# A change to a kernel

A Trainium2 kernel in raw Bass. Each change is traced through the code before it is run; then its result is given, and at the end why.

## The inputs

From the reference program:

~~~python
kernel_name = 'mk_gnn_preln_d1_gnn_r8_615f7c'
~~~

The reference program's inputs, by name, type and shape:

~~~text
x: float32 [1250, 768]
src: int32 [20000]
dst: int32 [20000]
edge_type_34: int32 [20000]
L0_gnn_W_rel: float32 [34, 768, 768]
L0_gnn_W_root: float32 [768, 768]
L0_gnn_b_rgcn: float32 [768]
L0_gnn_W_gcn: float32 [768, 768]
L0_gnn_b_gcn: float32 [768]
~~~

## The kernel

This version passes the check below. Parts that the changes do not touch are left out, as marked.

~~~python
import concourse.bass as bass
from concourse import mybir
from contextlib import ExitStack
def relational_gnn_kernel(
    nc: bass.Bass,
    x: bass.AP,
    src: bass.AP,
    dst: bass.AP,
    edge_type: bass.AP,
    W_rel: bass.AP,
    W_root: bass.AP,
    b_rgcn: bass.AP,
# ... lines 13 to 15 left out
):
    f32, f32r, f16, i32 = mybir.dt.float32, mybir.dt.float32r, mybir.dt.float16, mybir.dt.int32
    ALU = mybir.AluOpType
    ACT = mybir.ActivationFunctionType
    AX = mybir.AxisListType
    P = 128
    N, D = x.shape
    E = src.shape[0]
    R = W_rel.shape[0]
    ND, NB = 125, 10
    WIDE = 112
    PARTS = ((0, WIDE), (WIDE, ND))
    EP, ET = 125, 160
# ... lines 29 to 31 left out
    KC = D // P
    HALF = D // 2
    BANK = 512
    G = R + NB
    MSG_TILES = (E + R * P) // P
    U = 6
    AGG_TILES = -(-((E + NB * (P - 1)) // P) // U) * U
    TW = 192
    assert MSG_TILES % 2 == 0 and max(MSG_TILES, AGG_TILES) < TW
    assert MSG_TILES * P + ET < 1 << 15
    LAYERS = R + 2
# ... lines 43 to 47 left out
    SURE_PAIRS = ET // 2
    assert 2 * SURE_PAIRS <= MSG_TILES and ET % 2 == 0 and (MSG_TILES - 2 * SURE_PAIRS) % NB == 0
    AGG_GROUPS = AGG_TILES // U
# ... lines 51 to 57 stand in the diff
        return ap.rearrange("(b d) f -> d b f", b=NB)
    def weights(ap):
        return ap.rearrange("(c p) n -> p c n", c=KC)
    with ExitStack() as ctx:
        def sb(name, shape, dt):
            return ctx.enter_context(nc.sbuf_tensor(name, shape, dt))
        def sem(name):
            return ctx.enter_context(nc.semaphore(name))
        ring_at = -(-nc.sbuf_base // 32) * 32
        sb("ring_memory", [P, 5 * WN], f32)
        free_at = [ring_at + 8 * WN]
        def placed(name, shape, dt, size):
            here = free_at[0]
            free_at[0] += -(-size // 32) * 32
            assert free_at[0] <= ring_at + 16 * WN
            return nc.alloc_sbuf_tensor_at(name, shape, dt, offset=here)
# ... lines 74 to 80 stand in the diff
        alo = [sb(f"a_lo{u}", [P, KC, P], f32r) for u in range(2)]
# ... lines 82 to 88 stand in the diff
        dinv = sb("dinv", [ND, NB], f32)
        degree = sb("degree_kept", [ND, NB], f32)
        ident = sb("identity", [P, P], f32)
        iota_i = sb("iota_i", [P, R * NB], i32)
        iota_f = sb("iota_f", [P, TW], f32)
        iota_h = sb("iota_h", [P, R * NB], f16)
        part_i = sb("part_i", [P, 1], i32)
        part_f = sb("part_f", [P, 1], f32)
        invbuf = [sb(f"invbuf{u}", [P, 1], f32) for u in range(2)]
        selector = [sb(f"selector{u}", [P, P], f32) for u in range(3)]
        psT = [ctx.enter_context(nc.psum_tensor(f"psT{u}", [P, 2 * BANK], f32)) for u in range(2)]
        psY = [ctx.enter_context(nc.psum_tensor(f"psY{u}", [P, 2 * BANK], f32)) for u in range(2)]
        def tview(u, m):
            return psT[u][:, 0:D].rearrange("p (c m) -> p c m", c=KC)[:, :, 0:m]
# ... lines 103 to 106 left out
        def agg_psum(n):
            bank = (psY[0], psY[1], psT[0])[n]
            return bank[0:ND, :].rearrange("p (h n) -> p h n", h=2)[:, :, 0:HALF]
        def halves(ap):
            return ap.rearrange("p (h n) -> p h n", h=2)
# ... lines 112 to 118 stand in the diff
        s_dp1, s_dist, s_hotd = sem("dst_numbers_ready"), sem("distances_ready"), sem("dst_in_block_onehots_ready")
        s_wload, s_whi, s_wlo = sem("w_loaded"), sem("w_hi_ready"), sem("w_lo_ready")
        s_dT, s_dhi, s_dlo = sem("dense_transposed"), sem("dense_hi"), sem("dense_lo")
        s_dprod, s_dev = sem("dense_product"), sem("dense_evacuated")
        s_sm_in, s_sm = sem("small_operand"), sem("small_product")
        s_hot, s_tab = sem("onehots_ready"), sem("onehots_used")
        s_hot2, s_tab2 = sem("dst_onehots_ready"), sem("dst_onehots_used")
        s_tables2 = sem("dst_tables_ready")
# ... lines 127 to 142 stand in the diff
        s_self = sem("start_sums_ready")
        prep = ctx.enter_context(ExitStack())
        def tmp(name, shape, dt):
            return prep.enter_context(nc.sbuf_tensor(name, shape, dt))
        edges_i = placed("edges_i", [EP, 3, ET], i32, 12 * ET)
        src_f, dst_f, rel_f, blk_f, dp1_f, cell_f = (
# ... lines 149 to 153 left out
        pos_f = placed("pos_f", [EP, 2, ET], f32, 8 * ET)
        pos_i = placed("pos_i", [EP, 2, ET], i32, 8 * ET)
        DEEP = COLS // 2
        distance = rows[1][0:EP, :].bitcast(f16)[:, 0:DEEP * P].rearrange("p (k n) -> p k n", k=DEEP)
# ... lines 158 to 164 stand in the diff
        savec = tmp("first_column", [EP, G], f32)
        tri = tmp("tri", [P, P], f32)
        ones = tmp("ones", [P, P], f32)
# ... lines 168 to 172 left out
        sums = tmp("small_products", [1, 2, TW + 2 + NB], f32)
        upto = tmp("blocks_up_to", [G, NB], f32)
        tri_t = tmp("tri_tiles", [G, G], f32)
        cmpt = tmp("starts_compared", [G, 2, TW], f32)
        rel_t = tmp("rel_of_tile", [P, TW], f32)
# ... lines 178 to 184 stand in the diff
        oh_m1 = [placed(f"oh_m1{u}", [EP, MSG_TILES], f32, 4 * MSG_TILES) for u in range(DEEP)]
# ... lines 186 to 195 stand in the diff
            return isinstance(j, int) and j == 0
        def every_pair(eng, pair, between=None):
            pair(0)
# ... lines 199 to 206 left out
        def layer_of(eng, t):
            word = eng.value_load(ctrl[0:1, LAYER, bass.ds(t, 1)], min_val=0, max_val=4 * R - 1)
            return word // 4, (word // 2) % 2, word % 2
        def tiles_done(eng):
            return eng.value_load(ctrl[0:1, TOTAL, 0:1], min_val=2 * SURE_PAIRS, max_val=MSG_TILES)
        def later_groups(eng, group):
            with eng.Fori(1, SURE_GROUPS) as j:
                group(j)
            total = dst_tiles_done(eng)
            with eng.Fori(SURE_GROUPS, AGG_GROUPS) as j:
                with eng.If(U * j < total):
                    group(j)
        def dst_tiles_done(eng):
            return eng.value_load(ctrl[0:1, TOTAL, 1:2], min_val=U * SURE_GROUPS, max_val=AGG_TILES)
        def tiles_to_end(eng, b):
            if b == NB - 1:
                return dst_tiles_done(eng)
            return eng.value_load(ctrl[0:1, END, b:b + 1], min_val=1, max_val=AGG_TILES)
        @block.sync
        def _(sp):
            for n, a in enumerate((src, dst, edge_type)):
                sp.dma_start(edges_i[:, n, :], a.rearrange("(p t) -> p t", p=EP)).then_inc(s_edges, 16)
            for lo, hi in PARTS:
                sp.dma_start(xt[lo:hi, :, :], nodes(x)[lo:hi, :, :]).then_inc(s_x, 16)
# ... lines 231 to 237 stand in the diff
                sp.dma_start(wraw[:, :, :],
                             W_rel[bass.ds(r, 1), :, :].rearrange("o (c p) n -> p (o c) n", c=KC)
                             ).then_inc(s_wload, 16)
# ... lines 241 to 259 stand in the diff
                    sp.dma_start(xw_dram[b * ND + lo:b * ND + hi, :], acc[lo:hi, b, :]).then_inc(s_xwst, 16)
            for b in range(NB):
                sp.wait_ge(s_fin, b + 1)
                for lo, hi in PARTS:
                    sp.dma_start(out[b * ND + lo:b * ND + hi, :], acc[lo:hi, b, :]).then_inc(s_out, 16)
            sp.wait_ge(s_out, 32 * NB)
        @block.gpsimd
        def _(pool):
            nc.gpsimd.iota(iota_i[:, :], [[1, R * NB]], base=0, channel_multiplier=0).then_inc(s_iota, 1)
            nc.gpsimd.iota(part_i[:, :], [[0, 1]], base=0, channel_multiplier=1).then_inc(s_iota, 1)
            nc.gpsimd.memset(selector[0][:, :], 0.0).then_inc(s_zero, 1)
            for n in range(2):
                cs = slice(n * KC // 2, (n + 1) * KC // 2)
# ... lines 273 to 282 stand in the diff
            pool.wait_ge(s_hst, 32 * NB)
            def gather_h(t, u):
                nc.gpsimd.indirect_dma_start(
                    rows[u][:, :], None, h_dram,
                    bass.IndirectOffsetOnAxis(idx_src[:, t:t + 1], 0)).then_inc(s_rows[u], 16)
            def gather_inverse(t, u):
# ... lines 289 to 339 stand in the diff
                for n in range(2):
                    cs = slice(n * KC // 2, (n + 1) * KC // 2)
                    nc.scalar.copy(dest(cs), wraw[:, cs, :]).then_inc(s_whi, 1)
            def distances(g):
                if not (isinstance(g, int) and g == 0):
                    act.wait_ge(s_hotd, g)
                for k in range(DEEP):
                    last = nc.scalar.activation(distance[:, k, :], iota_h[0:EP, 1:P + 1], ACT.Abs,
                                                bias=dp1_f[:, bass.ds(g * DEEP + k, 1)], scale=-1.0)
                last.then_inc(s_dist, 1)
            def in_block_onehots(g, half):
                act.wait_ge(s_dist, g + 1)
                nc.scalar.activation(oh_d[:, half, :, :], distance[:, :, :], ACT.Relu,
                                     bias=ones[0:EP, 0:1], scale=-1.0).then_inc(s_hotd, 1)
# ... lines 354 to 406 left out
            act.wait_ge(s_tab, ET)
            split_hi(lambda cs: wr[:, 1, 0, cs, :])
            act.wait_ge(s_ctrl, 1)
            def tile_hi(t, u):
                act.wait_ge(s_T, t + 1)
                nc.scalar.copy(ahi[u][:, :, :], tview(0, P)).then_inc(s_hi, 1)
            def split_next_hi(t, very_first):
                rel, slot, first = layer_of(act, t)
                with act.If(first == 1):
                    if not very_first:
# ... lines 417 to 438 stand in the diff
                act.dma_start(inv_dram.rearrange("(b d r) o -> d b (r o)", b=NB, r=R)[lo:hi, :, :],
                              inv[lo:hi, :, :]).then_inc(s_invst, 16)
# ... lines 441 to 447 stand in the diff
                nc.scalar.activation(halves(acc[:, b, :]), yview(b % 2, ND), ACT.Copy,
                                     scale=dinv[:, b:b + 1]).then_inc(s_xw, 1)
            for b in range(NB):
                act.wait_ge(s_dT, NB + b + 1)
                if b >= 2:
                    act.wait_ge(s_dprod, NB + b - 1)
                nc.scalar.copy(ahi[b % 2][:, :, 0:ND], tview(1, ND)).then_inc(s_dhi, 1)
                if b:
                    gcn_out(b - 1)
# ... lines 457 to 465 stand in the diff
            V = nc.vector
            def step(ins):
                chain[0] += 1
                ins.then_inc(s_dve, 1)
                dve.wait_ge(s_dve, chain[0])
# ... lines 471 to 475 left out
                step(V.tensor_tensor(y, root, t, ALU.mult))
            dve.wait_ge(s_iota, 2)
            V.tensor_copy(part_f[:, :], part_i[:, :])
# ... lines 479 to 486 stand in the diff
            V.tensor_scalar(mcol[:, 5:6], part_f[:, :], float(R), None, ALU.is_ge)
            step(V.tensor_scalar(ident[:, :], iota_f[:, 0:P], part_f[:, 0:1], None, ALU.is_equal))
            V.tensor_scalar(masks[:, 0, :], ones[0:G, :], mcol[0:G, 0:1], mcol[0:G, 1:2], ALU.mult, ALU.mult)
# ... lines 490 to 492 left out
            def split_lo(dest, layer2):
                for n in range(2):
                    cs = slice(n * KC // 2, (n + 1) * KC // 2)
                    dve.wait_ge(s_whi, layer2 + (n + 1))
                    if not isinstance(layer2, int):
                        dve.sem_inc(s_passed)
                    V.tensor_tensor(dest(1, cs), wraw[:, cs, :], dest(0, cs).bitcast(f32),
                                    ALU.subtract).then_inc(s_wlo, 1)
# ... lines 501 to 505 left out
            def node_block():
                step(V.tensor_scalar(pos_i[:, 0, :], dst_f[:, :], float(RECIPROCAL), None, ALU.mult))
                step(V.tensor_scalar(pos_i[:, 0, :], pos_i[:, 0, :], 20, None, ALU.arith_shift_right))
                step(V.tensor_copy(blk_f[:, :], pos_i[:, 0, :]))
                step(V.scalar_tensor_tensor(dp1_f[:, :], blk_f[:, :], -float(ND), dst_f[:, :],
# ... lines 511 to 517 stand in the diff
                dve.wait_ge(s_dhi, b + 1)
                u = b if isinstance(b, int) and b < EARLY else 0
                V.tensor_tensor(alo[u][:, :, 0:ND], tview(0, ND), ahi[u][:, :, 0:ND].bitcast(f32),
                                ALU.subtract).then_inc(s_dlo, 1)
# ... lines 522 to 527 left out
            def totals():
                part, width = hot, ET
                part3 = scan[:, :].rearrange("p (g t) -> p g t", g=G)
                while width % 2 == 0 and width > ET // 8:
# ... lines 532 to 534 left out
                    part = part3
# ... lines 536 to 592 left out
            step(V.tensor_scalar(pos_i[:, :, :], pos_f[:, :, :], -1.0, None, ALU.add))
            step(V.tensor_scalar(lo_i, pos_i[:, :, :], P - 1, None, ALU.bitwise_and))
# ... lines 595 to 608 stand in the diff
            V.tensor_scalar(cmpt[:, 1, :], iota_f[0:G, :], ncol[:, 3:4], None,
                            ALU.is_equal).then_inc(s_sm_in, 1)
            def onehots(c, u):
                def col(a):
# ... lines 613 to 616 left out
                V.tensor_scalar(oh_c[u][:, :], iota_h[0:EP, :], col(cell_f[:, :]), None,
                                ALU.is_equal).then_inc(s_hot, 1)
# ... lines 619 to 624 left out
            V.tensor_copy(sums[0:1, 1, :], psY[1][0:1, BANK:BANK + TW + 2 + NB]).then_inc(s_sums, 1)
            def dst_onehots(c, u):
# ... lines 627 to 633 stand in the diff
            def root_block(b, peeled):
                for i in range(COLS):
# ... lines 636 to 658 left out
            step(V.tensor_scalar(tots[0:1, 0:AGG_GROUPS], tots[0:1, 0:AGG_GROUPS], sums[0:1, 1, TW + 1:TW + 2],
                                 None, ALU.is_lt))
# ... lines 661 to 676 stand in the diff
                V.tensor_tensor(alo[u][:, :, :], tview(0, P), ahi[u][:, :, :].bitcast(f32),
                                ALU.subtract).then_inc(s_lo, 1)
# ... lines 679 to 682 left out
                             .rearrange("p o c n -> p (o c) n"), 2 * rel + 4)
            columns = [True]
# ... lines 685 to 747 stand in the diff
                                ALU.subtract).then_inc(s_dlo, 1)
                if b >= 2:
                    sums_start(b - 2)
# ... lines 751 to 757 stand in the diff
            def transpose_block(source, u):
                for c in range(KC):
                    last = nc.tensor.transpose(tview(u, ND)[:, c, :], source[:, c * P:(c + 1) * P],
                                               ident[0:ND, 0:ND])
                last.then_inc(s_dT, 1)
            def product(a, m, w_hi, w_lo, bank, hs=(0, 1)):
                for h in hs:
                    o = bank[0:m, h * BANK:h * BANK + HALF]
                    for c in range(KC):
                        hi, lo = ahi[a][:, c, 0:m], alo[a][:, c, 0:m]
                        mm(o, hi, w_hi(c, h), start=(c == 0), stop=False)
                        mm(o, hi, w_lo(c, h), start=False, stop=False)
                        last = mm(o, lo, w_hi(c, h), start=False, stop=(c == KC - 1))
                return last
# ... lines 772 to 808 left out
            def root_block(b, peeled):
# ... lines 810 to 812 left out
                for i in range(COLS):
# ... lines 814 to 820 left out
                    if i == 12:
                        product(0, ND, static_w(0, 0), static_w(0, 1), psY[0], (1,)).then_inc(s_dprod, 1)
            pe.wait_ge(s_dev, EARLY)
            root_block(EARLY, True)
            with pe.Fori(EARLY + 1, NB) as b:
# ... lines 826 to 850 stand in the diff
                    if columns[0]:
# ... lines 852 to 892 stand in the diff
def kernel(**inputs):
    import numpy as _np
# ... lines 895 to 903 left out
    for i, (shape, dtype) in enumerate(_OUTS):
# ... lines 905 to 910 left out
~~~

## The check

Each version is built for the chip and then run in the instruction-level simulator with its race detector on. The run must end, and the outputs must be finite and agree with the reference within bounds. A version can fail by a data race, a semaphore race, a deadlock, NaN or inf, wrong values, a read of memory that it has not written, or a refusal by the build. The simulator fills memory that was never written with NaN and refuses most reads of bytes that still belong to an earlier tile.

## Change 1, to the kernel above

~~~diff
--- before.py
+++ after.py
@@ -51,7 +51,7 @@
     SURE_GROUPS = -(-E // (U * P))
     LAYER, BLK, TOTAL, END = range(4)
     h_dram = nc.dram_tensor("h_rows", (N, D), f32, kind="Internal").ap()
-    msg_dram = nc.dram_tensor("message_rows", (MSG_TILES * P, D), f32, kind="Internal").ap()
+    sum_dram = nc.dram_tensor("node_sums", (N + P, D), f32, kind="Internal").ap()
     inv_dram = nc.dram_tensor("inverse_counts", (N * R, 1), f32, kind="Internal").ap()
     xw_dram = nc.dram_tensor("xw_rows", (N, D), f32, kind="Internal").ap()
     def nodes(ap):
@@ -74,7 +74,12 @@
         wr = nc.alloc_sbuf_tensor_at("w_ring", [P, 2, 2, KC, D], f32r, offset=ring_at)
         wraw = nc.alloc_sbuf_tensor_at("w_raw", [P, KC, D], f32, offset=ring_at + 16 * WN)
         rows6 = wraw
-        xt = sb("x_nodes", [ND, NB, D], f32)
+        xt_at = -(-nc.sbuf_base // 32) * 32
+        sb("x_memory", [P, NB * D], f32)
+        xt = nc.alloc_sbuf_tensor_at("x_nodes", [ND, NB, D], f32, offset=xt_at)
+        rhi, rlo = ([nc.alloc_sbuf_tensor_at(f"rows_{name}{u}", [P, D], f32r, offset=xt_at + 4 * D * (2 * u + n))
+                     for u in range(2)] for n, name in enumerate(("hi", "lo")))
+        xe = nc.alloc_sbuf_tensor_at("x_at_end", [ND, NB, D], f32, offset=ring_at)
         acc = sb("acc", [ND, NB, D], f32)
         rows = [sb(f"h_gathered{u}", [P, D], f32) for u in range(2)]
         ahi = [sb(f"a_hi{u}", [P, KC, P], f32r) for u in range(2)]
@@ -82,7 +87,23 @@
         ysb = [sb(f"y_out{u}", [P, D], f32) for u in range(2)]
         idx_src = sb("idx_src", [P, TW], i32)
         idx_cell = sb("idx_cell", [P, TW], i32)
-        idx_msg = sb("idx_msg", [P, TW], i32)
+        late_at = [xt_at + 16 * D]
+        def after_x(name, shape, dt, size):
+            here = late_at[0]
+            late_at[0] += -(-size // 32) * 32
+            assert late_at[0] <= xt_at + 4 * NB * D
+            return nc.alloc_sbuf_tensor_at(name, shape, dt, offset=here)
+        dst1, into, apart, again, repeated = (
+            after_x(name, [P, TW], f32, 4 * TW) for name in ("row_dst_plus_1", "row_dst", "spare_row_less_dst",
+                                                              "row_is_spare", "repeated"))
+        sum_row = [sb(f"sum_row{u}", [P, 1], i32) for u in range(2)]
+        same = [after_x(f"same_dst{u}", [P, P], f32r, 4 * P) for u in range(2)]
+        earlier = sb("earlier_rows", [P, P], f32)
+        diag = [sb(f"dst_diagonal{u}", [P, P], f16) for u in range(2)]
+        ident_h = sb("identity_h", [P, P], f16)
+        ones_h = sb("ones_h", [P, P], f16)
+        repeats = after_x("repeats", [P, P], f32, 4 * P)
+        spare_row = sb("spare_row", [P, 1], f32)
         idx_xw = sb("idx_xw", [P, TW], i32)
         dloc = sb("dst_local", [P, TW], f32)
         ctrl = sb("ctrl", [1, 4, TW], i32)
@@ -112,7 +133,7 @@
         s_edges, s_x, s_bias = sem("edges_loaded"), sem("x_loaded"), sem("bias_loaded")
         s_iota = sem("iota_made")
         s_dve = sem("vector_step")
-        s_zero, s_fill = sem("zero_rows_made"), sem("zero_rows_stored")
+        s_zero, s_spare = sem("zero_rows_made"), sem("spare_rows_stored")
         s_stats, s_std, s_norm = sem("stats_ready"), sem("std_ready"), sem("norm_ready")
         s_h, s_hst = sem("h_ready"), sem("h_stored")
         s_pos, s_sums, s_ctrl = sem("places_ready"), sem("small_products_copied"), sem("control_table_ready")
@@ -127,16 +148,19 @@
         s_inv, s_invst = sem("inverse_ready"), sem("inverse_stored")
         s_deg, s_sdeg = sem("degree_ready"), sem("sqrt_degree_ready")
         s_tables = sem("tables_ready")
-        s_xb, s_rb = sem("x_plus_bias"), sem("root_plus_bias")
+        s_rb = sem("root_plus_bias")
         s_rows = [sem(f"rows_gathered{u}") for u in range(2)]
         s_invg = [sem(f"inverse_gathered{u}") for u in range(2)]
         s_T, s_hi, s_lo = sem("tile_transposed"), sem("tile_hi"), sem("tile_lo")
         s_prod, s_evac = sem("tile_product"), sem("tile_evacuated")
-        s_yst = [sem(f"messages_stored{u}") for u in range(2)]
-        s_g6 = [[sem(f"agg{ph}_gathered{u}") for u in range(U)] for ph in range(2)]
-        s_sel = [sem(f"agg{ph}_selector") for ph in range(2)]
-        s_ap = [sem(f"agg{ph}_product") for ph in range(2)]
-        s_aa = [sem(f"agg{ph}_added") for ph in range(2)]
+        s_rhi, s_rlo = sem("rows_hi"), sem("rows_lo")
+        s_diag, s_bc, s_same = sem("dst_diagonal"), sem("dst_broadcast"), sem("same_dst_ready")
+        s_dup, s_again, s_sidx = sem("repeated_rows_counted"), sem("repeated_rows_known"), sem("sum_row_ready")
+        s_sc, s_rootst = [sem(f"messages_added{u}") for u in range(2)], sem("root_stored")
+        s_accl = [sem(f"sums_loaded{b}") for b in range(NB)]
+        s_xe, s_bg, s_xeb = sem("x_loaded_again"), sem("gcn_bias_loaded"), sem("x_plus_gcn_bias")
+        s_g6 = [sem(f"agg_gathered{u}") for u in range(U)]
+        s_sel, s_ap, s_aa = sem("agg_selector"), sem("agg_product"), sem("agg_added")
         s_passed = sem("waits_passed")
         s_xw, s_xwst = sem("xw_ready"), sem("xw_stored")
         s_fin, s_out = sem("out_ready"), sem("out_stored")
@@ -158,7 +182,7 @@
         lo_i = pos_f[:, :, :].bitcast(i32)
         lo_f = tmp("lo_f", [EP, 2, ET], f32)
         hi_f = tmp("hi_f", [EP, 2, ET], f32)
-        edge_v = tmp("edge_values", [EP, 3, ET], f32)
+        edge_v = tmp("edge_values", [EP, 2, ET], f32)
         tot = tmp("totals", [EP, G], f32)
         tots = tmp("totals_scan", [EP, G], f32)
         delta = tmp("delta", [EP, G], f32)
@@ -178,7 +202,7 @@
         stats = tmp("bn_stats", [ND, 2, 6], f32)
         mv = tmp("mean_var", [ND, NB, 2], f32)
         nrm = tmp("norm", [ND, 3, NB], f32)
-        brow, bgcn = ysb[0][0:ND, :], ysb[1][0:ND, :]
+        brow, bgcn = ysb[0][0:ND, :], rows[0][0:ND, :]
         free_at[0] = scan_at
         oh_d = placed("dst_onehots", [EP, 2, DEEP, P], f16, 4 * DEEP * P)
         oh_lo1 = [placed(f"oh_lo1{u}", [EP, P], f32, 4 * P) for u in range(DEEP)]
@@ -186,10 +210,10 @@
         oh_c = [placed(f"oh_c{u}", [EP, NB * R], f16, 2 * NB * R) for u in range(DEEP)]
         assert free_at[0] <= pos_at
         oh_lo2 = [tmp(f"oh_lo2{u}", [EP, P], f16) for u in range(2)]
-        oh_m2 = [tmp(f"oh_m2{u}", [EP, 3, AGG_TILES], f16) for u in range(2)]
-        word = tmp("table_words", [P, 5, TW], i32)
-        cnt = tmp("cell_counts", [ND, NB, R], f32)
-        inv = tmp("inverse", [ND, NB, R], f32)
+        oh_m2 = [tmp(f"oh_m2{u}", [EP, 2, AGG_TILES], f16) for u in range(2)]
+        word = after_x("table_words", [P, 3, TW], i32, 12 * TW)
+        cnt = after_x("cell_counts", [ND, NB, R], f32, 4 * NB * R)
+        inv = after_x("inverse", [ND, NB, R], f32, 4 * NB * R)
         deg = tmp("degree", [ND, 3, NB], f32)
         block = ctx.enter_context(nc.Block())
         def first_pair(j):
@@ -231,7 +255,6 @@
             sp.dma_start(wraw[:, :, :], weights(W_root)).then_inc(s_wload, 16)
             for lo, hi in PARTS:
                 sp.dma_start(brow[lo:hi, :], b_rgcn.partition_broadcast(hi - lo)).then_inc(s_bias, 16)
-                sp.dma_start(bgcn[lo:hi, :], b_gcn.partition_broadcast(hi - lo)).then_inc(s_bias, 16)
             def load_relation(r):
                 sp.wait_ge(s_wlo, 2 * r + 2)
                 sp.wait_ge(s_whi, 2 * r + 2)
@@ -241,19 +264,28 @@
             sp.wait_ge(s_hst, 32 * EARLY)
             load_relation(0)
             sp.wait_ge(s_zero, 1)
-            part = (MSG_TILES - 2 * SURE_PAIRS) // NB * P
-            spare = part * D // (P * P)
-            for b in range(NB):
-                sp.wait_ge(s_hst, 32 * (b + 1))
-                at = 2 * SURE_PAIRS * P + b * part
-                sp.dma_start(msg_dram[at:at + part, :].rearrange("r (k d) -> (r k) d", d=P)
-                             .rearrange("(n p) d -> p n d", p=P),
-                             selector[0][:, :].unsqueeze(1).broadcast_to((P, spare, P))).then_inc(s_fill, 16)
+            sp.dma_start(sum_dram[N:N + P, :].rearrange("p (k d) -> p k d", d=P),
+                         selector[0][:, :].unsqueeze(1).broadcast_to((P, KC, P))).then_inc(s_spare, 16)
+            for b in range(NB):
+                sp.wait_ge(s_rb, b + 1)
+                for lo, hi in PARTS:
+                    sp.dma_start(sum_dram[b * ND + lo:b * ND + hi, :], acc[lo:hi, b, :]).then_inc(s_rootst, 16)
             with sp.Fori(1, R) as r:
                 load_relation(r)
             sp.wait_ge(s_wlo, 2 * R + 2)
             sp.wait_ge(s_whi, 2 * R + 2)
             sp.dma_start(wraw[:, :, :], weights(W_gcn)).then_inc(s_wload, 16)
+            for u in range(2):
+                sp.wait_ge(s_sc[u], tiles_done(sp) * 8)
+                sp.sem_inc(s_passed)
+            for b in range(NB):
+                for lo, hi in PARTS:
+                    sp.dma_start(acc[lo:hi, b, :], sum_dram[b * ND + lo:b * ND + hi, :]).then_inc(s_accl[b], 16)
+            for lo, hi in PARTS:
+                sp.dma_start(bgcn[lo:hi, :], b_gcn.partition_broadcast(hi - lo)).then_inc(s_bg, 16)
+            sp.wait_ge(s_dT, NB + 1)
+            for lo, hi in PARTS:
+                sp.dma_start(xe[lo:hi, :, :], nodes(x)[lo:hi, :, :]).then_inc(s_xe, 16)
             for b in range(NB):
                 sp.wait_ge(s_xw, b + 1)
                 for lo, hi in PARTS:
@@ -273,10 +305,8 @@
                 pool.wait_ge(s_whi, n + 1)
                 nc.gpsimd.tensor_tensor(wr[:, 0, 1, cs, :], wraw[:, cs, :], wr[:, 0, 0, cs, :].bitcast(f32),
                                         ALU.subtract).then_inc(s_wlo, 1)
-            pool.wait_ge(s_bias, 64)
-            for b in range(NB):
-                pool.wait_ge(s_h, b + 1)
-                nc.gpsimd.tensor_tensor(xt[:, b, :], xt[:, b, :], bgcn, ALU.add).then_inc(s_xb, 1)
+            pool.wait_ge(s_bias, 32)
+            for b in range(NB):
                 pool.wait_ge(s_dev, b + 1)
                 nc.gpsimd.tensor_tensor(acc[:, b, :], acc[:, b, :], brow, ALU.add).then_inc(s_rb, 1)
             pool.wait_ge(s_tables, 1)
@@ -289,51 +319,66 @@
                 nc.gpsimd.indirect_dma_start(
                     invbuf[u][:, :], None, inv_dram,
                     bass.IndirectOffsetOnAxis(idx_cell[:, t:t + 1], 0)).then_inc(s_invg[u], 16)
+            def add_messages(u):
+                nc.gpsimd.indirect_dma_start(
+                    sum_dram, bass.IndirectOffsetOnAxis(sum_row[u][:, 0:1], 0), ysb[u][:, :], None,
+                    compute_op=ALU.add).then_inc(s_sc[u], 16)
             def pair(j):
                 for u in range(2):
-                    pool.wait_ge(s_T, 2 * j + (u + 1))
-                    gather_h(2 * j + (u + 2), u)
-                    if not first_pair(j):
-                        pool.wait_ge(s_evac, 2 * j + (u - 1))
-                    gather_inverse(2 * j + u, u)
+                    t = 2 * j + u
+                    pool.wait_ge(s_rlo, t + 1)
+                    gather_h(t + 2, u)
+                    if t >= 2:
+                        pool.wait_ge(s_evac, t - 1)
+                    gather_inverse(t, u)
+                    if t >= 1:
+                        pool.wait_ge(s_evac, t)
+                        pool.wait_ge(s_sidx, t)
+                        if t >= 2:
+                            pool.wait_ge(s_sc[u], 16 * (t // 2))
+                        add_messages(1 - u)
             for u in range(2):
                 gather_h(u, u)
             pool.wait_ge(s_invst, 32)
-            pool.wait_ge(s_fill, 16 * NB)
+            pool.wait_ge(s_spare, 16)
+            pool.wait_ge(s_rootst, 32 * NB)
             for j in range(SURE_PAIRS):
                 pair(j)
             total = tiles_done(pool)
             for j in range(SURE_PAIRS, MSG_TILES // 2):
                 with pool.If(2 * j < total):
                     pair(j)
-            for ph, index, table in ((0, idx_msg, msg_dram), (1, idx_xw, xw_dram)):
-                def gather_rows(w, u):
-                    nc.gpsimd.indirect_dma_start(
-                        rows6[:, u, :], None, table,
-                        bass.IndirectOffsetOnAxis(index[:, w:w + 1], 0)).then_inc(s_g6[ph][u], 16)
-                def group(j):
-                    for u in range(U):
-                        pool.wait_ge(s_ap[ph], U * j + (u - U + 1))
-                        gather_rows(U * j + u, u)
-                if ph == 0:
-                    pool.wait_ge(s_tables2, 1)
-                    for u in range(2):
-                        pool.wait_ge(s_yst[u], tiles_done(pool) * 8)
-                        pool.sem_inc(s_passed)
-                    pool.wait_ge(s_whi, 2 * LAYERS)
-                    pool.wait_ge(s_wlo, 2 * LAYERS)
-                else:
-                    pool.wait_ge(s_ap[0], dst_tiles_done(pool))
-                    pool.sem_inc(s_passed)
-                    pool.wait_ge(s_xwst, 32 * NB)
+            pool.wait_ge(s_evac, tiles_done(pool))
+            pool.sem_inc(s_passed)
+            pool.wait_ge(s_sidx, tiles_done(pool))
+            pool.sem_inc(s_passed)
+            pool.wait_ge(s_sc[0], tiles_done(pool) * 8)
+            pool.sem_inc(s_passed)
+            add_messages(1)
+            pool.wait_ge(s_bg, 32)
+            pool.wait_ge(s_xe, 32)
+            for b in range(NB):
+                nc.gpsimd.tensor_tensor(xe[:, b, :], xe[:, b, :], bgcn, ALU.add).then_inc(s_xeb, 1)
+            def gather_rows(w, u):
+                nc.gpsimd.indirect_dma_start(
+                    rows6[:, u, :], None, xw_dram,
+                    bass.IndirectOffsetOnAxis(idx_xw[:, w:w + 1], 0)).then_inc(s_g6[u], 16)
+            def group(j):
                 for u in range(U):
-                    gather_rows(u, u)
-                for j in range(1, SURE_GROUPS):
+                    pool.wait_ge(s_ap, U * j + (u - U + 1))
+                    gather_rows(U * j + u, u)
+            pool.wait_ge(s_tables2, 1)
+            pool.wait_ge(s_whi, 2 * LAYERS)
+            pool.wait_ge(s_wlo, 2 * LAYERS)
+            pool.wait_ge(s_xwst, 32 * NB)
+            for u in range(U):
+                gather_rows(u, u)
+            for j in range(1, SURE_GROUPS):
+                group(j)
+            dst_total = dst_tiles_done(pool)
+            for j in range(SURE_GROUPS, AGG_GROUPS):
+                with pool.If(U * j < dst_total):
                     group(j)
-                dst_total = dst_tiles_done(pool)
-                for j in range(SURE_GROUPS, AGG_GROUPS):
-                    with pool.If(U * j < dst_total):
-                        group(j)
         @block.scalar
         def _(act):
             def split_hi(dest):
@@ -417,22 +462,26 @@
                         act.wait_ge(s_prod, t)
                     act.wait_ge(s_wload, rel * 16 + 48)
                     split_hi(lambda cs: wr[:, bass.ds(1 - slot, 1), 0, cs, :].rearrange("p o c n -> p (o c) n"))
+            def rows_hi(u, count):
+                act.wait_ge(s_rows[u], 16 * count)
+                nc.scalar.copy(rhi[u][:, :], rows[u][:, :]).then_inc(s_rhi, 1)
             def tile_out(t, u, j):
                 act.wait_ge(s_prod, t + 1)
                 act.wait_ge(s_invg[u], 16 * j + 16)
                 if not first_pair(j):
-                    act.wait_ge(s_yst[u], 16 * j)
+                    act.wait_ge(s_sc[u], 16 * j)
                 nc.scalar.activation(halves(ysb[u][:, :]), yview(u, P), ACT.Copy,
                                      scale=invbuf[u][:, 0:1]).then_inc(s_evac, 1)
-                act.wait_ge(s_evac, t + 1)
-                act.dma_start(msg_dram[bass.ds(t * P, P), :], ysb[u][:, :]).then_inc(s_yst[u], 16)
             def pair(j):
                 for u in range(2):
                     if not (first_pair(j) and u == 0):
                         act.wait_ge(s_prod, 2 * j + u)
                     tile_hi(2 * j + (u + 1), 1 - u)
+                    rows_hi(u, j + 2)
                     split_next_hi(2 * j + u, first_pair(j) and u == 0)
                     tile_out(2 * j + u, u, j)
+            rows_hi(0, 1)
+            rows_hi(1, 1)
             tile_hi(0, 0)
             act.wait_ge(s_inv, 1)
             for lo, hi in PARTS:
@@ -441,7 +490,6 @@
             act.wait_ge(s_deg, 1)
             nc.scalar.activation(deg[:, 1, :], deg[:, 0, :], ACT.Sqrt).then_inc(s_sdeg, 1)
             act.wait_ge(s_rb, NB)
-            act.wait_ge(s_xb, NB)
             every_pair(act, pair)
             def gcn_out(b):
                 act.wait_ge(s_dprod, NB + b + 1)
@@ -457,9 +505,9 @@
             gcn_out(NB - 1)
             act.wait_ge(s_xwst, 32 * NB)
             for b in range(NB):
-                act.wait_ge(s_aa[1], tiles_to_end(act, b))
+                act.wait_ge(s_aa, tiles_to_end(act, b))
                 act.sem_inc(s_passed)
-                nc.scalar.mul(acc[:, b, :], xt[:, b, :], dinv[:, b:b + 1]).then_inc(s_fin, 1)
+                nc.scalar.mul(acc[:, b, :], xe[:, b, :], dinv[:, b:b + 1]).then_inc(s_fin, 1)
         @block.vector
         def _(dve):
             chain = [0]
@@ -479,8 +527,12 @@
             V.tensor_copy(iota_h[:, :], iota_i[:, :])
             V.memset(ones[:, :], 1.0)
             V.memset(c128[:, :], float(P))
+            V.memset(ones_h[:, :], 1.0)
             step(V.tensor_copy(iota_f[:, :], iota_i[:, 0:TW]))
             V.tensor_scalar(tri[:, :], iota_f[:, 0:P], part_f[:, 0:1], None, ALU.is_gt)
+            V.tensor_scalar(earlier[:, :], iota_f[:, 0:P], part_f[:, 0:1], None, ALU.is_lt)
+            V.tensor_scalar(ident_h[:, :], iota_f[:, 0:P], part_f[:, 0:1], None, ALU.is_equal)
+            V.tensor_scalar(spare_row[:, :], part_f[:, :], float(N), None, ALU.add)
             V.tensor_scalar(mcol[:, 0:1], part_f[:, :], 1.0, None, ALU.is_ge)
             V.tensor_scalar(mcol[:, 1:2], part_f[:, :], float(R), None, ALU.is_lt)
             V.tensor_scalar(mcol[:, 2:3], part_f[:, :], float(R + 1), None, ALU.is_ge)
@@ -511,7 +563,8 @@
                                             ALU.mult, ALU.add))
                 V.scalar_tensor_tensor(cell_f[:, :], blk_f[:, :], float(R), rel_f[:, :], ALU.mult, ALU.add)
                 step(V.tensor_scalar(dp1_f[:, :], dp1_f[:, :], 1.0, None, ALU.add))
-                step(V.tensor_copy(edge_v[:, 2, :], src_f[:, :]))
+                V.tensor_scalar(dst_f[:, :], dst_f[:, :], 1.0, None, ALU.add)
+                step(V.tensor_copy(edge_v[:, 1, :], src_f[:, :]))
                 V.scalar_tensor_tensor(src_f[:, :], src_f[:, :], 2048.0, dst_f[:, :],
                                        ALU.mult, ALU.add).then_inc(s_dp1, 1)
             def dense_lo(b):
@@ -595,14 +648,7 @@
             step(V.tensor_scalar(pos_i[:, :, :], pos_i[:, :, :], 7, None, ALU.arith_shift_right))
             V.tensor_copy(lo_f[:, :, :], lo_i).then_inc(s_pos, 1)
             step(V.tensor_copy(hi_f[:, :, :], pos_i[:, :, :]))
-            step(V.tensor_scalar(pos_i[:, 1, :], lo_i[:, 0, :], 15, None, ALU.bitwise_and))
-            step(V.tensor_copy(pos_f[:, 1, :], pos_i[:, 1, :]))
-            step(V.scalar_tensor_tensor(edge_v[:, 1, :], pos_f[:, 1, :], float(P), dp1_f[:, :],
-                                        ALU.mult, ALU.add))
-            step(V.tensor_tensor(pos_f[:, 0, :], lo_f[:, 0, :], pos_f[:, 1, :], ALU.subtract))
-            step(V.tensor_scalar(pos_f[:, 0, :], pos_f[:, 0, :], 1.0 / 16, None, ALU.mult))
-            step(V.scalar_tensor_tensor(edge_v[:, 0, :], hi_f[:, 0, :], 8.0, pos_f[:, 0, :],
-                                        ALU.mult, ALU.add))
+            step(V.tensor_copy(edge_v[:, 0, :], dp1_f[:, :]))
             dve.wait_ge(s_sm, 3)
             step(V.tensor_copy(ncol[:, 3:4], psY[1][0:G, BANK:BANK + 1]))
             V.tensor_scalar(cmpt[:, 0, :], iota_f[0:G, :], ncol[:, 3:4], None, ALU.is_ge)
@@ -627,7 +673,7 @@
                 def col(a):
                     return a[:, bass.ds(c, 1)]
                 V.tensor_scalar(oh_lo2[u][:, :], iota_h[0:EP, 0:P], col(lo_f[:, 1, :]), None, ALU.is_equal)
-                for n in range(3):
+                for n in range(2):
                     last = V.tensor_scalar(oh_m2[u][:, n, :], iota_h[0:EP, 0:AGG_TILES], col(hi_f[:, 1, :]),
                                            col(edge_v[:, n, :]), ALU.is_equal, ALU.mult)
                 last.then_inc(s_hot2, 1)
@@ -661,16 +707,51 @@
             step(V.tensor_reduce(savec[0:1, 1:2], tots[0:1, 0:AGG_GROUPS], AX.X, ALU.add))
             V.tensor_scalar(ctrl[0:1, TOTAL, 1:2], savec[0:1, 1:2], float(U), float(U * SURE_GROUPS),
                             ALU.mult, ALU.max).then_inc(s_ctrl, 1)
-            for a in (idx_src, idx_cell, idx_msg, idx_xw):
+            for a in (idx_src, idx_cell, idx_xw):
                 V.memset(a[:, :], 0)
+            V.memset(dst1[:, :], 0.0)
             step(V.memset(dloc[:, :], -1.0))
             dve.wait_ge(s_tab, ET)
             M = MSG_TILES
             step(V.tensor_copy(word[:, 0, 0:M], psT[1][:, 0:M]))
             V.tensor_scalar(idx_src[:, 0:M], word[:, 0, 0:M], 11, None, ALU.arith_shift_right).then_inc(s_tables, 1)
             step(V.tensor_scalar(word[:, 1, 0:M], word[:, 0, 0:M], 2047, None, ALU.bitwise_and))
-            V.scalar_tensor_tensor(idx_cell[:, 0:M], word[:, 1, 0:M], float(R), rel_t[:, 0:M],
-                                   ALU.mult, ALU.add)
+            step(V.tensor_copy(dst1[:, 0:M], word[:, 1, 0:M]))
+            def diagonal(t, u):
+                V.tensor_scalar(diag[u][:, :], ident_h[:, :], dst1[:, bass.ds(t, 1)], None,
+                                ALU.mult).then_inc(s_diag, 1)
+            diagonal(0, 0)
+            diagonal(1, 1)
+            V.tensor_scalar(again[:, :], dst1[:, :], 0.0, None, ALU.is_equal)
+            step(V.tensor_scalar(into[:, :], dst1[:, :], -1.0, None, ALU.add))
+            V.tensor_scalar(apart[:, :], into[:, :], spare_row[:, 0:1], -1.0, ALU.subtract, ALU.mult)
+            step(V.tensor_scalar(word[:, 2, :], into[:, :], 0.0, None, ALU.max))
+            step(V.scalar_tensor_tensor(idx_cell[:, 0:M], word[:, 2, 0:M], float(R), rel_t[:, 0:M],
+                                        ALU.mult, ALU.add))
+            def same_dst(t, u, bank):
+                dve.wait_ge(s_bc, t + 1)
+                col = dst1[:, bass.ds(t, 1)]
+                V.tensor_scalar(same[u][:, :], bank, col, None, ALU.is_equal).then_inc(s_same, 1)
+                dve.wait_ge(s_same, t + 1)
+                V.tensor_tensor(repeats[:, :], same[u][:, :].bitcast(f32), earlier[:, :],
+                                ALU.mult).then_inc(s_dup, 1)
+                dve.wait_ge(s_dup, 2 * t + 1)
+                V.tensor_reduce(repeated[:, bass.ds(t, 1)], repeats[:, :], AX.X, ALU.add).then_inc(s_dup, 1)
+            def sum_rows(t, u, j):
+                dve.wait_ge(s_dup, 2 * t + 2)
+                V.tensor_scalar(again[:, bass.ds(t, 1)], repeated[:, bass.ds(t, 1)], again[:, bass.ds(t, 1)], 1.0,
+                                ALU.max, ALU.min).then_inc(s_again, 1)
+                if not first_pair(j):
+                    dve.wait_ge(s_sc[u], 16 * j)
+                dve.wait_ge(s_again, t + 1)
+                V.tensor_scalar(sum_row[u][:, :], apart[:, bass.ds(t, 1)], again[:, bass.ds(t, 1)],
+                                into[:, bass.ds(t, 1)], ALU.mult, ALU.add).then_inc(s_sidx, 1)
+            def rows_lo(t, u):
+                dve.wait_ge(s_rhi, t + 1)
+                V.tensor_tensor(rlo[u][:, :], rows[u][:, :], rhi[u][:, :].bitcast(f32),
+                                ALU.subtract).then_inc(s_rlo, 1)
+            for u in range(2):
+                same_dst(u, u, psY[1][:, u * BANK:u * BANK + P])
             split_lo(lambda part, cs: wr[:, 1, part, cs, :], 2)
             def tile_lo(t, u):
                 dve.wait_ge(s_hi, t + 1)
@@ -685,63 +766,39 @@
             def pair(j):
                 for u in range(2):
                     tile_lo(2 * j + (u + 1), 1 - u)
+                    diagonal(2 * j + (u + 2), u)
+                    rows_lo(2 * j + (u + 2), u)
                     if columns[0]:
                         if not first_pair(j):
                             dve.wait_ge(s_tab2, 2 * j + (u - 1))
                         dst_onehots(2 * j + u, u)
+                    same_dst(2 * j + (u + 2), u, psT[1][:, BANK:BANK + P])
+                    sum_rows(2 * j + u, u, j)
                     split_next_lo(2 * j + u)
             def unpack():
                 columns[0] = False
                 A = AGG_TILES
                 dve.wait_ge(s_tab2, ET)
-                V.tensor_copy(idx_xw[:, 0:A], psT[1][:, 2 * A:3 * A])
-                V.tensor_copy(word[:, 0, 0:A], psT[1][:, 0:A])
-                step(V.tensor_copy(word[:, 1, 0:A], psT[1][:, A:2 * A]))
-                step(V.tensor_scalar(word[:, 2, 0:A], word[:, 1, 0:A], 7, None, ALU.arith_shift_right))
-                V.scalar_tensor_tensor(idx_msg[:, 0:A], word[:, 0, 0:A], 16.0, word[:, 2, 0:A],
-                                       ALU.mult, ALU.add)
-                step(V.tensor_scalar(word[:, 3, 0:A], word[:, 1, 0:A], P - 1, None, ALU.bitwise_and))
-                V.tensor_scalar(dloc[:, 0:A], word[:, 3, 0:A], -1.0, None, ALU.add).then_inc(s_tables2, 1)
+                V.tensor_copy(idx_xw[:, 0:A], psT[1][:, A:2 * A])
+                V.tensor_scalar(dloc[:, 0:A], psT[1][:, 0:A], -1.0, None, ALU.add).then_inc(s_tables2, 1)
                 dve.wait_ge(s_sdeg, 1)
                 V.tensor_copy(degree[:, :], deg[:, 0, :])
                 inverse_sqrt(dinv[:, :], deg[:, 0, :], deg[:, 1, :], deg[:, 2, :])
+            rows_lo(0, 0)
             tile_lo(0, 0)
+            rows_lo(1, 1)
             step(V.tensor_copy(cnt[:, :, :], psT[1][0:ND, BANK:BANK + NB * R].rearrange("p (b r) -> p b r", b=NB)))
             V.tensor_reduce(deg[:, 0, :], cnt[:, :, :], AX.X, ALU.add)
             step(V.tensor_scalar(inv[:, :, :], cnt[:, :, :], 1.0, None, ALU.max))
             V.tensor_scalar(deg[:, 0, :], deg[:, 0, :], 1.0, None, ALU.add).then_inc(s_deg, 1)
             V.reciprocal(inv[:, :, :], inv[:, :, :]).then_inc(s_inv, 1)
             every_pair(dve, pair, unpack)
-            def aggregate(ph, into):
-                def select(w, u):
-                    V.tensor_scalar(selector[u][:, :], iota_f[:, 0:P], dloc[:, bass.ds(w, 1)], None,
-                                    ALU.is_equal).then_inc(s_sel[ph], 1)
-                def add(w, u):
-                    blk = dve.value_load(ctrl[0:1, BLK, bass.ds(w, 1)], min_val=0, max_val=NB - 1)
-                    dve.wait_ge(s_ap[ph], w + 1)
-                    if not (isinstance(w, int) and w == 0):
-                        dve.wait_ge(s_aa[ph], w)
-                    sums = into[:, bass.ds(blk, 1), :].rearrange("p o (h n) -> p (o h) n", h=2)
-                    V.tensor_tensor(sums, agg_psum(u), sums, ALU.add).then_inc(s_aa[ph], 1)
-                select(0, 0)
-                select(1, 1)
-                for w in range(U):
-                    select(w + 2, (w + 2) % 3)
-                    add(w, w % 3)
-                def group(j):
-                    for u in range(U):
-                        select(U * j + (u + 2), (u + 2) % 3)
-                        add(U * j + u, u % 3)
-                later_groups(dve, group)
-            dve.wait_ge(s_rb, NB)
-            dve.wait_ge(s_fill, 16 * NB)
-            aggregate(0, acc)
             step(V.tensor_tensor(deg[:, 1, :], degree[:, :], dinv[:, :], ALU.mult))
             def sums_start(b):
                 dve.wait_ge(s_xw, b + 1)
-                V.scalar_tensor_tensor(xt[:, b, :], xt[:, b, :], deg[:, 1, b:b + 1], acc[:, b, :],
+                dve.wait_ge(s_xeb, b + 1)
+                V.scalar_tensor_tensor(xe[:, b, :], xe[:, b, :], deg[:, 1, b:b + 1], acc[:, b, :],
                                        ALU.mult, ALU.add).then_inc(s_self, 1)
-            dve.wait_ge(s_xb, NB)
             for b in range(NB):
                 dve.wait_ge(s_dhi, NB + b + 1)
                 V.tensor_tensor(alo[b % 2][:, :, 0:ND], tview(1, ND), ahi[b % 2][:, :, 0:ND].bitcast(f32),
@@ -751,7 +808,26 @@
             sums_start(NB - 2)
             sums_start(NB - 1)
             dve.wait_ge(s_self, NB)
-            aggregate(1, xt)
+            def select(w, u):
+                V.tensor_scalar(selector[u][:, :], iota_f[:, 0:P], dloc[:, bass.ds(w, 1)], None,
+                                ALU.is_equal).then_inc(s_sel, 1)
+            def add(w, u):
+                blk = dve.value_load(ctrl[0:1, BLK, bass.ds(w, 1)], min_val=0, max_val=NB - 1)
+                dve.wait_ge(s_ap, w + 1)
+                if not (isinstance(w, int) and w == 0):
+                    dve.wait_ge(s_aa, w)
+                sums = xe[:, bass.ds(blk, 1), :].rearrange("p o (h n) -> p (o h) n", h=2)
+                V.tensor_tensor(sums, agg_psum(u), sums, ALU.add).then_inc(s_aa, 1)
+            select(0, 0)
+            select(1, 1)
+            for w in range(U):
+                select(w + 2, (w + 2) % 3)
+                add(w, w % 3)
+            def group(j):
+                for u in range(U):
+                    select(U * j + (u + 2), (u + 2) % 3)
+                    add(U * j + u, u % 3)
+            later_groups(dve, group)
         @block.tensor
         def _(pe):
             mm = nc.tensor.matmul
@@ -826,25 +902,35 @@
                 root_block(b, False)
             def dst_move(c, u, start, stop):
                 pe.wait_ge(s_hot2, c + 1)
-                mm(psT[1][:, 0:3 * AGG_TILES], oh_lo2[u][:, :],
+                mm(psT[1][:, 0:2 * AGG_TILES], oh_lo2[u][:, :],
                    oh_m2[u][:, :, :].rearrange("p v t -> p (v t)"), start=start, stop=stop,
                    skip_group_check=True).then_inc(s_tab2, 1)
-            def tile_transpose(t, u, count):
-                pe.wait_ge(s_rows[u], 16 * count)
+            def broadcast_dst(t, u, bank):
+                pe.wait_ge(s_diag, t + 1)
+                mm(bank, ones_h[:, :], diag[u][:, :], start=True, stop=True).then_inc(s_bc, 1)
+            def tile_merge(t, u):
+                pe.wait_ge(s_same, t + 1)
+                pe.wait_ge(s_rlo, t + 1)
                 for c in range(KC):
-                    last = nc.tensor.transpose(tview(0, P)[:, c, :], rows[u][:, c * P:(c + 1) * P], ident[:, :])
+                    cs = slice(c * P, (c + 1) * P)
+                    mm(tview(0, P)[:, c, :], rhi[u][:, cs], same[u][:, :], start=True, stop=False)
+                    last = mm(tview(0, P)[:, c, :], rlo[u][:, cs], same[u][:, :], start=False, stop=True)
                 last.then_inc(s_T, 1)
             def tile_product(t, u):
                 rel, slot, _ = layer_of(pe, t)
                 pe.wait_ge(s_wlo, 2 * rel + 4)
                 part = [wr[:, bass.ds(slot, 1), k, :, :].rearrange("p o c n -> p (o c) n") for k in range(2)]
-                product(u, P, lambda c, h: part[0][:, c, h * HALF:(h + 1) * HALF],
-                        lambda c, h: part[1][:, c, h * HALF:(h + 1) * HALF], psY[u]).then_inc(s_prod, 1)
+                def half(h):
+                    return product(u, P, lambda c, h: part[0][:, c, h * HALF:(h + 1) * HALF],
+                                   lambda c, h: part[1][:, c, h * HALF:(h + 1) * HALF], psY[u], (h,))
+                half(0)
+                broadcast_dst(t + 2, u, psT[1][:, BANK:BANK + P])
+                half(1).then_inc(s_prod, 1)
             columns = [True]
             def pair(j):
                 for u in range(2):
                     pe.wait_ge(s_lo, 2 * j + (u + 1))
-                    tile_transpose(2 * j + (u + 1), 1 - u, j + (1 + u))
+                    tile_merge(2 * j + (u + 1), 1 - u)
                     if not first_pair(j):
                         pe.wait_ge(s_evac, 2 * j + (u - 1))
                     tile_product(2 * j + u, u)
@@ -852,41 +938,39 @@
                         dst_move(2 * j + u, u, first_pair(j) and u == 0, False)
             def columns_done():
                 columns[0] = False
-            pe.wait_ge(s_tables, 1)
-            tile_transpose(0, 0, 1)
+            for u in range(2):
+                broadcast_dst(u, u, psY[1][:, u * BANK:u * BANK + P])
+            tile_merge(0, 0)
             every_pair(pe, pair, columns_done)
             pe.wait_ge(s_evac, tiles_done(pe))
-            def aggregate(ph):
-                def sums(w, u, count):
-                    pe.wait_ge(s_sel[ph], w + 1)
-                    pe.wait_ge(s_g6[ph][u], 16 * count)
-                    for h in range(2):
-                        last = mm(agg_psum(u % 3)[:, h, :], selector[u % 3][:, 0:ND],
-                                  rows6[:, u, :][:, h * HALF:(h + 1) * HALF], start=True, stop=True)
-                    last.then_inc(s_ap[ph], 1)
-                for u in range(U):
-                    if u >= 3:
-                        pe.wait_ge(s_aa[ph], u - 2)
-                    sums(u, u, 1)
-                def group(j):
-                    for u in range(U):
-                        pe.wait_ge(s_aa[ph], U * j + (u - 2))
-                        sums(U * j + u, u, j + 1)
-                later_groups(pe, group)
-            aggregate(0)
             slot = (R + 1) % 2
-            pe.wait_ge(s_aa[0], tiles_to_end(pe, 0))
+            pe.wait_ge(s_accl[0], 32)
             transpose_block(acc[:, 0, :], 1)
-            pe.wait_ge(s_aa[0], dst_tiles_done(pe))
             for b in range(NB):
                 pe.wait_ge(s_dlo, NB + b + 1)
                 if b < NB - 1:
+                    pe.wait_ge(s_accl[b + 1], 32)
                     transpose_block(acc[:, b + 1, :], 1)
                 if b >= 2:
                     pe.wait_ge(s_xw, b - 1)
                 product(b % 2, ND, static_w(slot, 0), static_w(slot, 1), psY[b % 2]).then_inc(s_dprod, 1)
             pe.wait_ge(s_xw, NB)
-            aggregate(1)
+            def sums(w, u, count):
+                pe.wait_ge(s_sel, w + 1)
+                pe.wait_ge(s_g6[u], 16 * count)
+                for h in range(2):
+                    last = mm(agg_psum(u % 3)[:, h, :], selector[u % 3][:, 0:ND],
+                              rows6[:, u, :][:, h * HALF:(h + 1) * HALF], start=True, stop=True)
+                last.then_inc(s_ap, 1)
+            for u in range(U):
+                if u >= 3:
+                    pe.wait_ge(s_aa, u - 2)
+                sums(u, u, 1)
+            def group(j):
+                for u in range(U):
+                    pe.wait_ge(s_aa, U * j + (u - 2))
+                    sums(U * j + u, u, j + 1)
+            later_groups(pe, group)
 _INS = ['x', 'src', 'dst', 'edge_type_34', 'L0_gnn_W_rel', 'L0_gnn_W_root', 'L0_gnn_b_rgcn', 'L0_gnn_W_gcn',
         'L0_gnn_b_gcn']
 _OUTS = [((1250, 768), 'float32')]
~~~

### Trace

**Step 1, hunks in order.**
- `msg_dram` goes; `sum_dram` has N+P rows.
- `xt` becomes an overlay on `x_memory`. `rhi`/`rlo` and the `after_x` tensors lie over it; `xe` lies at `ring_at`.
- `idx_msg` goes. New: `sum_row`, `same`, `earlier`, `diag`, `ident_h`, `ones_h`, `repeats`, `spare_row`.
- Semaphores: `s_fill`, `s_xb` and `s_yst` go and the two-phase agg sets become single; `s_spare`, `s_rhi`, `s_rlo`, `s_diag`, `s_bc`, `s_same`, `s_dup`, `s_again`, `s_sidx`, `s_sc`, `s_rootst`, `s_accl`, `s_xe`, `s_bg`, `s_xeb` come.
- `edge_v` and `oh_m2` shrink to two planes; `bgcn` moves to `rows[0]`; `word`, `cnt`, `inv` move.
- SP stores spare and root rows, later loads the sums, `bgcn` and `xe`.
- Pool accumulates messages into DRAM, adds `bgcn`, and runs one aggregation.
- ACT adds `rows_hi` and loses its message store.
- DVE adds diagonals, equality matrices, row choice and `rows_lo`.
- PE replaces the tile transpose by a merge, and puts a broadcast between product halves.

**Step 2, sizes.** D=768, ET=160, E=20000. The parameter name suggests R=34: then MSG_TILES=190, 190-160=30 divides by 10, and `iota_i` is wide enough for TW=192. AGG_TILES=168. `x_memory` is 30720 bytes. `rhi`/`rlo` use 12288. The rest is 5·768 + 1024 + 512 + 2304 + 1360 + 1360 = 10400, ending at 22688. The assert holds. Tensors outside the overlay shrink overall: about 8.6 KB removed, 1.6 KB added. `xe` takes 30720 bytes at `ring_at`; ring slot 0 is 8·4608=36864 bytes, so slot 1 is untouched. `slot = (R + 1) % 2` is 1, so W_gcn is not under `xe`.

**Step 3, is x still needed when overwritten?** `rows_hi(0, 1)` waits for gathered h rows, and Pool starts those after `s_hst` reaches 320, so every h block was made from x. DVE's `memset(dst1)` follows the root blocks, whose `dense_lo` waits `s_dhi`, behind h transposes. The norm lines are left out, but these waits cover all ten blocks. Pool's old reads of `xt` are removed together with the `s_xb` waits.

**Step 4, words.** `dst_f` is incremented without a step, and `src_f*2048+dst_f` reads it. Between them stands a stepped copy: its completion wait comes after the increment on the in-order DVE, so the read is ordered. The largest word is below 2^24. A pad decodes to 0: `into=-1`, `again=1`, `apart=N+p+1`, giving row N+p. A first occurrence gives `into`; a repeat gives N+p. `earlier[p,q]` is q<p, which counts earlier equals. Are the indices unique within one DMA? Each real dst keeps one row and all others go to their own p, so yes; the Trainium skill's warning in "DMA: Bandwidth & Descriptors" about repeated destinations is met. `idx_cell` uses max(into,0), so it stays in range.

**Step 5, the merge.** The broadcast gives bank[p,q]=dst1[q]; fp16 holds 1250 exactly. `same` is symmetric, so the merge gives out[feat,m] = sum of h[q] with equal dst. All rows of a tile share the relation, so one inverse count fits the group. Hi and lo for chunk c run adjacently; the next chunk's start clears bits only after chunk c is finished. Operands are f32r on both sides. For `broadcast_dst`, both are f16.

**Step 6, psT[1] bank 1.** `cnt` lies there. Could broadcast(2) overwrite it? PE waits `s_diag` ≥ 3; `diagonal(2, 0)` comes in DVE pair(0), after the stepped `cnt` copy. Broadcast(3) waits for `s_diag` ≥ 4, issued after `same_dst(2)` read the bank. `dst_move` accumulates in bank 0 over 336 columns, a different zero region. Broadcasts 0 and 1 use the two banks of psY[1]; `tile_product(1)` follows `tile_merge(1)`, which waits `s_same` ≥ 2. No collision appears.

**Step 7, reuse in SBUF, middle trip t=2j+u.** `same[u]` for t+2 is written after `tile_lo(t+1)` saw `s_hi` ≥ t+2, hence merge(t) ended. `rhi[u]` likewise follows `tile_hi(t+1)`. `diag[u]` follows the `s_bc` wait of `same_dst(t)`. `rows[u]` is regathered after `s_rlo` ≥ t+1, which implies ACT's read. `invbuf[u]` waits `s_evac` ≥ t-1. `ysb[u]` and `sum_row[u]` wait `s_sc[u]` ≥ 16j. The highest column, 189+2=191, fits 192 and was memset.

**Step 8, accumulate order.** At t=1 Pool adds tile 0. At t=2 it waits `s_sc[0]` ≥ 16, then adds tile 1. At t=3 it waits `s_sc[1]` ≥ 16, then adds tile 2. At the end `s_sc[0]` ≥ 8·total precedes the final `add_messages(1)`. Thus accumulates never overlap, as the Trainium skill's accumulating-DMA rule in "DMA: Bandwidth & Descriptors" needs. The start waits `s_spare` ≥ 16 and `s_rootst` ≥ 320. SP reads the sums only after both counts.

**Step 9, can the loop lock?** At step t, PE merge(t+1) needs `s_same` and `s_rlo` ≥ t+2, made at DVE step t-1. ACT then does `tile_hi(t+1)`, and DVE `tile_lo(t+1)` and `diagonal(t+2)`, which releases the broadcast inside product t. ACT `rows_hi(t+2)` needs Pool's gather at step t; Pool's step t-1 ended on `s_evac` and `s_sidx` ≥ t-1, both from step t-2. `tile_out(t)` needs the add of t-2 at Pool step t-1. Every edge points back. Of the weights, SP's `s_rb` waits need only the root weights, and relation 0 is already loaded.

**Step 10, the tail.** PE transposes `acc[0]` into psT[1] after `s_accl[0]` ≥ 32; that stands behind `s_sidx` ≥ total, and `sum_rows(total-1)` follows the last `same_dst` and `tile_lo(total)`. `bgcn` overwrites `rows[0]` behind the same chain. `xe` loads after `s_dT` ≥ NB+1, reached by PE after all tile products. Pool's additions precede its `s_xwst` wait, and `sums_start` waits `s_xeb`, so there is no cycle. `acc` is reloaded after root stores completed; the final write waits `s_xwst` and `s_aa`.

**Step 11, phase two.** Plane 0 is dst-in-block+1, plane 1 is src up to 1249, exact in fp16. `unpack` reads 0:A and A:2A accordingly, and empty places give dloc -1. `s_bias` now totals 32 and Pool waits 32. Remaining waits count from zero on the single sets.

**Step 12, weighing.** No fault was found. The riskiest new access is the DRAM accumulate into `sum_dram`, closed by `pool.wait_ge(s_sc[u], 16 * (t // 2))`. Residual doubt lies in left-out lines that may use `dst_f` or `xt`, and in builder limits. The forecast is a pass.

Verdict before the run: it passes the check (chance of passing: 82 in 100).

### Result

The version passed the check. It also gave the right result on a Trainium2 chip.

## Why change 1 passed

A near version failed with a semaphore race:

~~~text
SemaphoreRace: PE (I-8321) waits for semaphore $158 sums_loaded >= 32, which can be met by SP (I-191) (incremented it to 16), SP (I-192) (incremented it to 32) and also by SP (I-197) (incremented it to 112), SP (I-198) (incremented it to 128): on hardware the wait may pass after either.
~~~

From that version to this one (the hunks that bear on the fault; 5 others are left out):

~~~diff
--- before.py
+++ after.py
@@ -157,5 +157,6 @@
         s_diag, s_bc, s_same = sem("dst_diagonal"), sem("dst_broadcast"), sem("same_dst_ready")
         s_dup, s_again, s_sidx = sem("repeated_rows_counted"), sem("repeated_rows_known"), sem("sum_row_ready")
-        s_sc, s_rootst, s_accl = sem("messages_added"), sem("root_stored"), sem("sums_loaded")
+        s_sc, s_rootst = [sem(f"messages_added{u}") for u in range(2)], sem("root_stored")
+        s_accl = [sem(f"sums_loaded{b}") for b in range(NB)]
         s_xe, s_bg, s_xeb = sem("x_loaded_again"), sem("gcn_bias_loaded"), sem("x_plus_gcn_bias")
         s_g6 = [sem(f"agg_gathered{u}") for u in range(U)]
@@ -275,9 +276,10 @@
             sp.wait_ge(s_whi, 2 * R + 2)
             sp.dma_start(wraw[:, :, :], weights(W_gcn)).then_inc(s_wload, 16)
-            sp.wait_ge(s_sc, tiles_done(sp) * 16)
-            sp.sem_inc(s_passed)
+            for u in range(2):
+                sp.wait_ge(s_sc[u], tiles_done(sp) * 8)
+                sp.sem_inc(s_passed)
             for b in range(NB):
                 for lo, hi in PARTS:
-                    sp.dma_start(acc[lo:hi, b, :], sum_dram[b * ND + lo:b * ND + hi, :]).then_inc(s_accl, 16)
+                    sp.dma_start(acc[lo:hi, b, :], sum_dram[b * ND + lo:b * ND + hi, :]).then_inc(s_accl[b], 16)
             for lo, hi in PARTS:
                 sp.dma_start(bgcn[lo:hi, :], b_gcn.partition_broadcast(hi - lo)).then_inc(s_bg, 16)
@@ -334,5 +336,5 @@
                         pool.wait_ge(s_sidx, t)
                         if t >= 2:
-                            pool.wait_ge(s_sc, 16 * (t - 1))
+                            pool.wait_ge(s_sc[u], 16 * (t // 2))
                         add_messages(1 - u)
             for u in range(2):
@@ -944,10 +945,10 @@
             pe.wait_ge(s_evac, tiles_done(pe))
             slot = (R + 1) % 2
-            pe.wait_ge(s_accl, 32)
+            pe.wait_ge(s_accl[0], 32)
             transpose_block(acc[:, 0, :], 1)
             for b in range(NB):
                 pe.wait_ge(s_dlo, NB + b + 1)
                 if b < NB - 1:
-                    pe.wait_ge(s_accl, 32 * b + 64)
+                    pe.wait_ge(s_accl[b + 1], 32)
                     transpose_block(acc[:, b + 1, :], 1)
                 if b >= 2:
~~~

The reload of the node sums is the place that could break. SP issues twenty loads into `acc`, two per block, without a wait between them, and PE transposes each block as it arrives. Here each block counts alone: `.then_inc(s_accl[b], 16)` is met by `pe.wait_ge(s_accl[0], 32)` and `pe.wait_ge(s_accl[b + 1], 32)`. Only the two loads of that block can bring the value to 32, so 32 means both have landed.

The near version put all twenty on one `s_accl`. Its message names the PE wait for `sums_loaded >= 32`, which I-191 and I-192 can meet, and also I-197 and I-198, the seventh and eighth increments (112 and 128). By their count these are likely the two loads of block 3. The deciding rule is in the message and in the Trainium skill, "DMA: Bandwidth & Descriptors": DMAs in flight that share a semaphore can fill each other's count, since engines finish independently. PE could then transpose part of `acc[:, 0, :]` before it landed. The near version on a chip: not run.

Another new DMA stream is the accumulate into `sum_dram`. `pool.wait_ge(s_sc[u], 16 * (t // 2))` completes the previous add before the next, and each add touches a spare or first-occurrence row once.

The trace in hindsight. The forecast was right. Steps 8 and 10 decided it, with step 4 on unique rows. Step 10 quoted `s_accl[0]` ≥ 32 but never asked whether another block's load could meet it, the risk that the near version shows.

Step 2 is false in "= 10400, ending at 22688": `after_x` rounds 1360 up to 1376 for `cnt` and `inv`, so the sum is 10432 and the end 22720, still under 30720. Its R=34 was a guess from the input name. Step 3 leaned partly on left-out norm lines. The pass, in the simulator and on the chip, settles the doubt about unseen uses of `xt` and `dst_f` and about builder limits, for the tested inputs.

To carry over. Where a change issues several DMAs back to back and a consumer waits for them one part at a time, check that each intermediate wait is on a semaphore that only that part's DMAs increment, or that every increment the wait does not count is ordered after the wait or after the increments it counts.
